# A change to a kernel

A Trainium2 kernel in raw Bass. Each change is traced through the code before it is run; then its result is given, and at the end why.

## The inputs

From the reference program:

~~~python
kernel_name = 'mk_conv_seq_d2_conv_nchw192_r2_9e36c9'
~~~

The reference program's inputs, by name, type and shape:

~~~text
x: float32 [8, 96, 64, 64]
L0_conv_plk_filter: float32 [96, 1, 17, 17]
L0_conv_bn1_gamma: float32 [96]
L0_conv_bn1_beta: float32 [96]
L0_conv_bn1_mean: float32 [96]
L0_conv_bn1_var: float32 [96]
L0_conv_pw_weight: float32 [96, 96]
L0_conv_bn2_gamma: float32 [96]
L0_conv_bn2_beta: float32 [96]
L0_conv_bn2_mean: float32 [96]
L0_conv_bn2_var: float32 [96]
L0_conv_se_w1: float32 [32, 96]
L0_conv_se_b1: float32 [32]
L0_conv_se_w2: float32 [96, 32]
L0_conv_se_b2: float32 [96]
L0_conv_gamma: float32 [1]
L1_conv_ln_g: float32 [96]
L1_conv_ln_b: float32 [96]
L1_conv_W_in: float32 [96, 384]
L1_conv_conv_w: float32 [192, 4]
L1_conv_conv_b: float32 [192]
L1_conv_W_xproj: float32 [192, 38]
L1_conv_W_dt: float32 [6, 192]
L1_conv_b_dt: float32 [192]
L1_conv_A_log: float32 [192, 16]
L1_conv_D: float32 [192]
L1_conv_W_out: float32 [192, 96]
~~~

## The kernel

This version passes the check below. Parts that the changes do not touch are left out, as marked.

~~~python
from contextlib import ExitStack
from functools import partial
import concourse.bass as bass
from concourse import mybir
F32 = mybir.dt.float32
BF16 = mybir.dt.bfloat16
ALU = mybir.AluOpType
ACT = mybir.ActivationFunctionType
AX_X = mybir.AxisListType.X
P = 128
B, C, H, W = 8, 96, 64, 64
L = H * W
# ... lines 13 to 22 left out
FCOLS = SHIFTS * 2
FROWS = 2 * K
YG = 4
NYG = H // YG
DI = 192
HALF = DI // 2
DS = 16
DR = 6
DCONV = 4
T = 1024
SL = 512
NS = L // SL
CHUNKS = L // T
HALO = DCONV - 1
XN = T + 2 * HALO
GC = P // DS
UNITS = DI // GC
HU = UNITS // 2
QN = 32 // GC
ITERS = B * CHUNKS
EXP_LN = 6
LEAD = 6
POOL_UNITS = (2, 6, 10, 18)
def upper(ap):
    return ap.bitcast(BF16)[:, 1::2]
def wait(eng, sem, count, when=True):
    if when is True or not isinstance(when, (bool, int)) or when:
        eng.wait_ge(sem, count)
def over_slices(eng, *stages):
    most = max(lead for lead, _ in stages)
    def image(b, last=False):
        for s in range(NS):
            for lead, what in stages:
                if s + lead < NS:
                    what(b, s + lead)
                elif not last:
                    what(b + 1, s + lead - NS)
    for s in range(most):
        for lead, what in stages:
            if s >= most - lead:
                what(0, s - (most - lead))
    image(0)
    with eng.Fori(1, B - 1) as b:
        image(b)
    image(B - 1, last=True)
def after(eng, sem, count):
    if not isinstance(count, int) or count > 0:
# ... lines 70 to 72 left out
def convolution(nc, d, hs):
    with ExitStack() as ctx:
        def sb(name, shape, dt=F32):
            return ctx.enter_context(nc.sbuf_tensor(name, shape, dt))
        def sem(name):
            return ctx.enter_context(nc.semaphore(name))
# ... lines 79 to 92 left out
        pw = [ctx.enter_context(nc.psum_tensor(f"pw{i}", [P, SL], F32)) for i in range(2)]
        pc = [ctx.enter_context(nc.psum_tensor(f"pc{i}", [P, SL], F32)) for i in range(CB)]
# ... lines 95 to 109 left out
        after = [range(NYG // CB * i, NYG // CB * (i + 1)) for i in range(CB)]
        with nc.Block() as block:
# ... lines 112 to 140 left out
            def evacuate_weights(eng, copy, s, buf, bank, yg, batches_before):
                if batches_before is not None:
# ... lines 143 to 171 left out
            def _(dve):
# ... lines 173 to 179 left out
                nc.vector.scalar_tensor_tensor(filt_tmp, upper(f), masks[:, 0:1], f, ALU.mult, ALU.add).then_inc(filt_step, 1)
                dve.wait_ge(filt_step, 1)
                nc.vector.scalar_tensor_tensor(f, upper(filt_tmp), masks[:, 1:2], filt_tmp, ALU.mult, ALU.add).then_inc(filt_step, 1)
# ... lines 183 to 185 left out
                nc.vector.tensor_tensor(scale[:, :], bnt[:, 1, :], bnp[:, 0, :], ALU.mult).then_inc(bn_dve, 1)
                dve.wait_ge(bn_dve, 2)
                nc.vector.tensor_tensor(bnt[:, 2, :], scale[:, :], bnp[:, 2, :], ALU.mult).then_inc(bn_dve, 1)
# ... lines 189 to 193 left out
                def batch_norm(s, buf, loads):
                    dve.wait_ge(x_in[buf], 16 * loads)
                    for c in range(CB):
                        at = s * CB + c
                        last = nc.vector.tensor_scalar(xpad[buf][:, c, :, NEAR:NEAR + XH], xraw[buf][:, c, :, :],
                                                       scale[:, bass.ds(at, 1)], shift[:, bass.ds(at, 1)], ALU.mult, ALU.add)
                    last.then_inc(x_ready, 1)
                def next_norm(i, par):
                    wait(dve, conv_done[1 - par], CB * (i + par), True)
# ... lines 203 to 239 left out
def pointwise(nc, d, hs, gate):
    with ExitStack() as ctx:
        def sb(name, shape, dt=F32):
            return ctx.enter_context(nc.sbuf_tensor(name, shape, dt))
        def sem(name):
            return ctx.enter_context(nc.semaphore(name))
# ... lines 246 to 263 left out
        pt = [ctx.enter_context(nc.psum_tensor(f"pt{i}", [P, SL], F32)) for i in range(2)]
        pp = [ctx.enter_context(nc.psum_tensor(f"pp{i}", [P, SL], F32)) for i in range(2)]
        ps = [ctx.enter_context(nc.psum_tensor(f"ps{i}", [P, SL], F32)) for i in range(2)]
# ... lines 267 to 279 left out
        loads = [(ident[:, :], d["ident"]), (wpw[:, :], d["pw_t"]), (se1[:, :], d["se_w1_t"]), (se2[:, :], d["se_w2_t"]),
                 (b1[:, :], d["se_b1"].unsqueeze(1)), (b2[:, :], d["se_b2"].unsqueeze(1)),
                 (gam[:, :], d["gamma"].partition_broadcast(C))]
        loads += [(bn[:, i:i + 1], d["bn2_" + n].unsqueeze(1)) for i, n in enumerate(("gamma", "beta", "mean", "var"))]
        with nc.Block() as block:
            @block.sync
            def _(sp):
                for dst, src in loads:
# ... lines 288 to 294 left out
            def _(pe):
                pe.wait_ge(p_in, 16 * len(loads))
# ... lines 297 to 316 left out
            def _(dve):
# ... lines 318 to 321 left out
                nc.vector.tensor_tensor(bt[:, 2:3], bt[:, 1:2], bn[:, 0:1], ALU.mult).then_inc(bn_v, 1)
                dve.wait_ge(bn_v, 2)
                nc.vector.tensor_tensor(bt[:, 1:2], bt[:, 2:3], bn[:, 2:3], ALU.mult).then_inc(bn_v, 1)
# ... lines 325 to 334 left out
                nc.vector.tensor_scalar(mean[:, :], mean[:, :], 1.0 / L, None, ALU.mult).then_inc(se_mean, 1)
                dve.wait_ge(se_sig, 1)
                nc.vector.tensor_scalar(gate[:, :], sig[:, :], gam[:, 0:1], None, ALU.mult)
            @block.scalar
            def _(act):
                act.wait_ge(p_in, 16 * len(loads))
# ... lines 341 to 355 left out
def normalise(nc, d, gate):
    RING = 8
    NM = 4
    with ExitStack() as ctx:
        def sb(name, shape, dt=F32):
            return ctx.enter_context(nc.sbuf_tensor(name, shape, dt))
        def sem(name):
            return ctx.enter_context(nc.semaphore(name))
# ... lines 364 to 376 left out
        pm = [ctx.enter_context(nc.psum_tensor(f"pm{i}", [P, SL], F32)) for i in range(NM)]
        pv = [ctx.enter_context(nc.psum_tensor(f"pv{i}", [P, SL], F32)) for i in range(NM)]
# ... lines 379 to 381 left out
        stored = [sem(f"ln_stored{i}") for i in range(RING)]
# ... lines 383 to 393 left out
        with nc.Block() as block:
            @block.sync
            def _(sp):
# ... lines 397 to 409 left out
                for r in range(RING):
                    sp.wait_ge(stored[r], 16 * (B * NS // RING))
            @block.vector
            def _(dve):
# ... lines 414 to 416 left out
                def add(b, s):
# ... lines 418 to 420 left out
                    nc.vector.scalar_tensor_tensor(x1[:, r, :], h_in[:, r, :], gate[:, bass.ds(b, 1)], x_in[:, r, :],
                                                   ALU.mult, ALU.add).then_inc(added, 1)
# ... lines 423 to 428 left out
                def gain(b, s):
                    r = s % RING
                    dve.wait_ge(scaled, NS * b + s + 1)
                    after(dve, stored[r], 16 * (NS // RING * b + s // RING))
                    nc.vector.tensor_scalar(xo[:, r, :], xs[:, r, :], lng[:, 0:1], lng[:, 1:2], ALU.mult, ALU.add).then_inc(affine, 1)
# ... lines 434 to 447 left out
            def _(act):
# ... lines 449 to 462 left out
                def store(b, s):
                    act.wait_ge(affine, NS * b + s + 1)
                    act.dma_start(xn[b, :, HALO + s * SL:HALO + (s + 1) * SL], xo[:, s % RING, :]).then_inc(stored[s % RING], 16)
                over_slices(act, (4, square), (3, invert), (0, store))
            @block.gpsimd
            def _(pool):
                def scale(b, s):
# ... lines 470 to 473 left out
                    nc.gpsimd.tensor_tensor(xs[:, r, :], xc[:, r, :], rs[:, r, :], ALU.mult).then_inc(scaled, 1)
                over_slices(pool, (0, scale))
def weights(nc, d, w):
    with ExitStack() as ctx:
        def sb(name, shape, dt=F32):
            return ctx.enter_context(nc.sbuf_tensor(name, shape, dt))
        def sem(name):
            return ctx.enter_context(nc.semaphore(name))
# ... lines 482 to 488 left out
        a_log = sb("a_log", [P, QN, UNITS])
        ident = sb("ident_w", [HALF, HALF])
        pd = [ctx.enter_context(nc.psum_tensor(f"pd{i}", [P, SL], F32)) for i in range(2)]
# ... lines 492 to 494 left out
        loads = [(w_in[:, :], d["w_in"][:, 0:DI]),
# ... lines 496 to 498 left out
        loads += [(states[i * DS:(i + 1) * DS, :], d["ident"][0:DS, 0:DS]) for i in range(3)]
        for k in range(QN):
            rows = slice(32 * k, 32 * k + 32)
            loads.append((w["gather"][rows, :], d["gather"].rearrange("(g s) n -> g s n", s=DS)[:, 0:4, 32 * k:32 * k + 32]))
            for q in range(QN):
                loads.append((a_log[rows, q, :], d["a_log"].rearrange("(g s) n -> g s n", s=DS)[:, 4 * q:4 * q + 4, :]))
        with nc.Block() as block:
            @block.sync
            def _(sp):
                for dst, src in loads:
                    sp.dma_start(dst, src).then_inc(w_loaded, 16)
            @block.scalar
            def _(act):
                act.wait_ge(w_loaded, 16 * len(loads))
# ... lines 513 to 519 left out
            def _(pe):
                pe.wait_ge(w_loaded, 16 * len(loads))
                for h in range(2):
                    nc.tensor.matmul(pd[h][0:HALF, 0:DI], wx_t[:, h * HALF:(h + 1) * HALF], wdt[:, :], start=True, stop=True).then_inc(w_prod, 1)
            @block.vector
            def _(dve):
                dve.wait_ge(w_loaded, 16 * len(loads))
                for k in range(DCONV):
                    nc.vector.tensor_tensor(w["conv"][:, k, :], w_in[:, :], taps[:, k, :], ALU.mult)
                for q in range(QN):
                    nc.vector.tensor_copy(w["spread"][:, q, :].rearrange("p (c s) -> p c s", s=4),
                                          states[:, 4 * q:4 * q + 4].unsqueeze(1).broadcast_to([3 * DS, 32, 4]))
                for h in range(2):
                    nc.vector.tensor_scalar(w["skip"][:, h, :], ident[:, :], skip[:, h:h + 1], None, ALU.mult)
                    dve.wait_ge(w_prod, h + 1)
                    nc.vector.tensor_copy(w["dt_bc"][:, h, 0:HALF], pd[h][0:HALF, 0:HALF])
                    nc.vector.tensor_copy(w["dt_bc"][:, h, HALF:P], wx[:, h, DR:])
                    nc.vector.tensor_copy(w["dt"][:, h, :], pd[h][0:HALF, HALF:DI])
def scan(nc, d, w):
    with ExitStack() as ctx:
        def sb(name, shape, dt=F32):
            return ctx.enter_context(nc.sbuf_tensor(name, shape, dt))
        def sem(name):
            return ctx.enter_context(nc.semaphore(name))
        def pair(name, make=None):
            return [(make or sem)(f"{name}{i}") for i in range(2)]
        DRIVE_LAG, SCAN_LAG, C_LAG = 1, 2, 3
        BY_POOL = POOL_UNITS
        POOL_QUADS = tuple(sorted({n % 8 // 2 for n in BY_POOL}))
        POOL_LEAD = 2
        NDA, NSLOT, NHR, NHC = 4, 3, 4, 6
        dt_rep = pair("dt_rep", lambda n: sb(n, [P, 2, T]))
        u_rep = pair("u_rep", lambda n: sb(n, [P, 2, T]))
        c_rep = [sb(f"c_rep{q}", [P, T]) for q in range(QN)]
        b_rep = {q: sb(f"b_rep{q}", [P, T]) for q in POOL_QUADS}
        stack_b = pair("stack_b", lambda n: sb(n, [3 * DS, T]))
        decay = [sb(f"decay{i}", [P, T]) for i in range(NDA)]
        drive_p = pair("drive_p", lambda n: sb(n, [P, T]))
        hring = [sb(f"hring{i}", [P, T]) for i in range(NHR)]
        hc = [sb(f"hc{i}", [P, T]) for i in range(NHC)]
        carry = sb("carry", [P, 2, UNITS])
        ends = sb("ends", [P, 3, UNITS])
        xn = sb("xn", [C, XN])
        xc = sb("xc", [HALF, 2, T])
        xa = pair("xa", lambda n: sb(n, [HALF, 2, T]))
        y_sb = sb("y_sb", [P, SL])
        soft = [sb("soft0", [P, T]), sb("soft1", [HALF, T])]
        dt_sb = pair("dt_sb", lambda n: sb(n, [HALF, T]))
        u_sb = sb("u_sb", [HALF, T])
        b3 = sb("b3", [P, 3, P])
        u_ps = [ctx.enter_context(nc.psum_tensor(f"u_ps{i}", [P, 2 * SL], F32)) for i in range(NSLOT)]
        y_ps = ctx.enter_context(nc.psum_tensor("y_ps", [P, SL], F32))
        prep_ps = ctx.enter_context(nc.psum_tensor("prep_ps", [P, SL], F32))
        zeroed = sem("zeroed")
        b_spread = sem("b_spread")
        decay_ready = sem("decay_ready")
        drive_ready = sem("drive_ready")
        pool_drive = sem("pool_drive")
        scanned = sem("scanned")
        kept = sem("kept")
        carried = sem("carried")
        c_applied = sem("c_applied")
        summed = sem("summed")
        y_ready = sem("y_ready")
        y_stored = sem("y_stored")
        xn_in = sem("xn_in")
        prep_done = sem("prep_done")
        prep_out = sem("prep_out")
        silu_done = sem("silu_done")
        soft_step = sem("soft_step")
        dt_ready = sem("dt_ready")
        u_ready = sem("u_ready")
        b_split = sem("b_split")
# ... lines 593 to 595 left out
        stack_in = pair("stack_in")
        c_in = [sem(f"c_in{q}") for q in range(QN)]
        b_in = {q: sem(f"b_in{q}") for q in POOL_QUADS}
        dt_stored = pair("dt_stored")
        u_stored = pair("u_stored")
        dt_in = pair("dt_in")
        u_in = pair("u_in")
# ... lines 603 to 611 left out
        U_AT = (8, 15)
        BSPLIT_AT = 11
        XN_AT = 2
        BC_AT, B_RAW_AT, B_SPLIT_STORE_AT, STACK_AT = 5, 7, 13, 15
        B_AT = tuple(11 + i for i in range(len(POOL_QUADS)))
        C_AT = (16, 18, 20, 22)
        DT_STORE_AT = (7, 14)
        U_STORE_AT = (9, 16)
        NG = UNITS // 8
        Y_STORE_AT = tuple(8 * (g + 1) + 2 if g < NG - 1 else UNITS for g in range(NG))
        NPD = len(BY_POOL)
        NDD = UNITS - NPD
        def by_dve(n):
            return sum(1 for m in range(n) if m not in BY_POOL)
        def by_pool(n):
            return n - by_dve(n)
        def drives(n, pn):
            return NDD * pn + by_dve(n + 1)
        def pool_drives(n, pn):
            return NPD * pn + by_pool(n + 1)
        def group(n):
            return n // 8, n % 8 // 2, n % 2
        def place(n, dr):
            g = NG * dr + n // 8
            return g % 2, g // 2 + 1
        def earlier(lag, u, n, it, dr):
            if isinstance(u, int) and u < lag:
                return None
            if n >= lag:
                return u - lag, n - lag, it, dr
            return u - lag, n - lag + UNITS, it - (1 - dr), 1 - dr
        def later(lead, u, n, it, dr):
            if n + lead < UNITS:
                return u + lead, n + lead, it, dr
            return u + lead, n + lead - UNITS, it + dr, 1 - dr
        def run(eng, *tasks):
            for kind, pn in (("conv", 0), ("prep", 0), ("conv", 1)):
                for m in range(UNITS):
                    for has, what in tasks:
                        if has == kind:
                            what(m, pn, 0, pn)
            for n in range(LEAD):
                for kind, what in tasks:
                    if kind == "front":
                        what(n, n, 0, 0)
            with eng.Fori(0, ITERS) as it:
                for dr in range(2):
                    p = 2 * it + dr
                    for m in range(UNITS):
                        n = m + LEAD
                        where = (n, it, dr) if n < UNITS else (n - UNITS, it + dr, 1 - dr)
                        for kind, what in tasks:
                            if kind == "front":
                                what(UNITS * p + n, *where)
                            elif kind == "back":
                                what(m, p, it, dr)
                            elif kind == "prep":
                                what(m, p + 1, it + dr, 1 - dr)
                            else:
                                what(m, p + 2, it + 1, dr)
                    for kind, what in tasks:
                        if kind == "back":
                            what(UNITS, p, it, dr)
        with nc.Block() as block:
            @block.sync
            def _(sp):
                def ready(*counts):
                    return [c if isinstance(c, int) else sp.snap(sp.to_reg(c)) for c in counts]
# ... lines 680 to 683 left out
                def load_dt(u, n, it, dr):
                    pn = 2 * it + dr
                    stored, free = ready(16 * 3 * (pn + 1), u - 8)
                    if n == 0:
                        sp.wait_ge(dt_stored[0], stored)
                    if n == 8:
                        sp.wait_ge(dt_stored[1], stored)
                    wait(sp, decay_ready, free, not isinstance(u, int) or u >= 16)
                    r, _ = place(n, dr)
                    sp.dma_start(dt_rep[r][:, :, :].rearrange("p b t -> p (b t)"), rows_by_four(d["dt_scr"][dr], n // 8)).then_inc(dt_in[r], 16)
                def load_u(u, n, it, dr):
                    pn = 2 * it + dr
                    was = earlier(9, u, n, it, dr)
                    first = isinstance(u, int) and u < 16
                    counts = (0, 0) if first else (drives(was[1], 2 * was[2] + was[3]), pool_drives(was[1], 2 * was[2] + was[3]))
                    stored, dve_free, pool_free = ready(16 * 3 * (pn + 1), *counts)
                    if n == 0:
                        sp.wait_ge(u_stored[0], stored)
                    if n == 8:
                        sp.wait_ge(u_stored[1], stored)
                    wait(sp, drive_ready, dve_free, not first)
                    wait(sp, pool_drive, pool_free, not first)
                    r, _ = place(n, dr)
                    sp.dma_start(u_rep[r][:, :, :].rearrange("p b t -> p (b t)"), rows_by_four(d["u_scr"][dr], n // 8)).then_inc(u_in[r], 16)
                def front(u, n, it, dr):
                    if isinstance(u, int) and u == 0:
# ... lines 710 to 715 left out
                def conv(m, pn, it, dr):
                    if m == XN_AT:
                        it = it if isinstance(it, int) else it % ITERS
                        wait(sp, prep_done, NPREP * (pn - 1) + 4, not isinstance(pn, int) or pn > 0)
                        sp.dma_start(xn[:, :], d["xn_scr"][it // CHUNKS, :, bass.ds(tokens(it, dr), XN)]).then_inc(xn_in, 16)
                def prep(m, pn, it, dr):
                    first = isinstance(pn, int)
                    bc = d["bc_scr"][dr]
                    if m == BC_AT:
                        out, = ready(NPREP * pn + 6)
                        sp.wait_ge(prep_out, out)
                        sp.dma_start(bc, soft[0][HALF:P, :]).then_inc(bc_stored, 16)
                    if m == B_RAW_AT:
                        stored, free = ready(16 * (pn + 1), 16 * pn)
                        sp.wait_ge(bc_stored, stored)
                        wait(sp, b_split_stored, free, pn)
                        sp.dma_start(b3[:, 0, :], bc[0:DS, :].rearrange("s (g c) -> (s g) c", c=P)).then_inc(b_raw_in, 16)
                    if m == B_SPLIT_STORE_AT:
                        made, = ready(2 * (pn + 1))
                        sp.wait_ge(b_split, made)
                        sp.dma_start(d["split_scr"][dr].rearrange("i p c -> p i c"), b3[:, :, :]).then_inc(b_split_stored, 16)
                    if m == STACK_AT:
                        stored, free = ready(16 * (pn + 1), NDD * (pn - 1))
                        wait(sp, b_spread, free, not first)
                        sp.wait_ge(b_split_stored, stored)
                        sp.dma_start(stack_b[dr][:, :], d["split_scr"][dr].rearrange("i (s g) c -> (i s) (g c)", s=DS)).then_inc(stack_in[dr], 16)
                    for k, q in enumerate(POOL_QUADS):
                        if m == B_AT[k]:
                            last = max(n for n in BY_POOL if n % 8 // 2 == q)
                            free, = ready(pool_drives(last, pn - 1))
                            wait(sp, pool_drive, free, not first)
                            sp.dma_start(b_rep[q][:, :], bc[4 * q:4 * q + 4, :].unsqueeze(0).broadcast_to([32, 4, T])).then_inc(b_in[q], 16)
                    for q in range(QN):
                        if m == C_AT[q]:
                            free, = ready(UNITS * (pn - 1) + 8 * (NG - 1) + 2 * q + 2)
                            wait(sp, c_applied, free, not first)
                            sp.dma_start(c_rep[q][:, :], bc[DS + 4 * q:DS + 4 * q + 4, :].unsqueeze(0).broadcast_to([32, 4, T])).then_inc(c_in[q], 16)
                    for h in range(2):
                        if m == DT_STORE_AT[h]:
                            made, free = ready(2 * pn + h + 1, UNITS * (pn - 1))
                            sp.wait_ge(dt_ready, made)
                            wait(sp, decay_ready, free, not first)
                            for j in range(3):
                                block = 3 * h + j
                                sp.dma_start(d["dt_scr"][dr][block // 2, :, block % 2, :], dt_sb[h][32 * j:32 * j + 32, :]).then_inc(dt_stored[h], 16)
                        if m == U_STORE_AT[h]:
                            made, dve_free, pool_free = ready(2 * pn + h + 1, NDD * (pn - 1), NPD * (pn - 1))
                            sp.wait_ge(u_ready, made)
                            wait(sp, drive_ready, dve_free, not first)
                            wait(sp, pool_drive, pool_free, not first)
# ... lines 766 to 768 left out
                def back(m, p, it, dr):
                    if m in Y_STORE_AT:
                        g = Y_STORE_AT.index(m)
                        made, = ready(NG * p + g + 1)
# ... lines 773 to 778 left out
                                             y_sb[at:at + 32, :]).then_inc(y_stored, 16)
                run(sp, ("front", front), ("prep", prep), ("conv", conv), ("back", back))
                LAST = 2 * ITERS
                sp.wait_ge(y_stored, 16 * 4 * NG * LAST)
                sp.wait_ge(xn_in, 16 * (LAST + 2))
                sp.wait_ge(b_raw_in, 16 * (LAST + 1))
                sp.wait_ge(stack_in[0], 16 * (ITERS + 1))
                for q in range(QN):
                    sp.wait_ge(c_in[q], 16 * (LAST + 1))
                for q in POOL_QUADS:
                    sp.wait_ge(b_in[q], 16 * (LAST + 1))
                for h in range(2):
                    sp.wait_ge(dt_stored[h], 16 * 3 * (LAST + 1))
                    sp.wait_ge(u_stored[h], 16 * 3 * (LAST + 1))
                dt_loads = (UNITS * LAST + LEAD + 7) // 8 + 1
                u_loads = (UNITS * LAST + LEAD + 5) // 8 + 1
                for r in range(2):
                    sp.wait_ge(dt_in[r], 16 * len(range(r, dt_loads, 2)))
                    sp.wait_ge(u_in[r], 16 * len(range(r, u_loads, 2)))
            @block.tensor
            def _(pe):
                def front(u, n, it, dr):
                    if (was := earlier(DRIVE_LAG, u, n, it, dr)) is None:
                        return
                    v, nv, itv, drv = was
                    if nv in BY_POOL:
                        return
                    g, q, b = group(nv)
                    if nv == 0:
                        pe.wait_ge(stack_in[drv], 16 * (itv + 1))
                    wait(pe, scanned, v - NSLOT + 1, not isinstance(v, int) or v >= NSLOT)
                    for i in range(2):
                        sl = slice(i * SL, (i + 1) * SL)
                        mm = nc.tensor.matmul(u_ps[nv % NSLOT][:, sl], w["spread"][:, q, :], upper(stack_b[drv][:, sl]), start=True, stop=True)
                    mm.then_inc(b_spread, 1)
                def back(m, p, it, dr):
                    if m == UNITS:
                        return
                    g = m // 8
                    if m % 2:
                        n0 = m - 1
                        pe.wait_ge(c_applied, UNITS * p + n0 + 2)
                        if n0 % 8 == 0:
                            pe.wait_ge(y_ready, NG * p + g)
                        for n in (n0, n0 + 1):
                            _, q, b = group(n)
                            for i in range(2):
                                at = 32 * (2 * b + i)
                                last = nc.tensor.matmul(y_ps[at:at + 32, :], w["gather"][:, :], hc[n % NHC][:, i * SL:(i + 1) * SL],
                                                        start=(q == 0), stop=(q == QN - 1))
                        last.then_inc(summed, 2)
                    if m % 8 == SKIP_AT:
                        for b in range(2):
                            h, j = divmod(2 * g + b, 3)
                            for i in range(2):
                                at = 32 * (2 * b + i)
                                nc.tensor.matmul(y_ps[at:at + 32, :], w["skip"][:, h, 32 * j:32 * j + 32],
                                                 xa[dr][:, h, i * SL:(i + 1) * SL], start=False, stop=False)
                def product(k, pn, it, dr):
                    if k < 4 * DCONV:
# ... lines 839 to 842 left out
                        if tap == 0:
                            wait(pe, prep_out, NPREP * pn + g, not isinstance(pn, int) or pn + g > 0)
                        at = s * SL + (tap if dr == 0 else 2 * HALO - tap)
                        mm = nc.tensor.matmul(prep_ps[0:HALF, :], w["conv"][:, tap, h * HALF:(h + 1) * HALF],
                                              xn[:, at:at + SL], start=(tap == 0), stop=(tap == DCONV - 1))
                        if tap == DCONV - 1:
                            mm.then_inc(prep_done, 1)
# ... lines 850 to 852 left out
                    if part == 0:
                        pe.wait_ge(silu_done, pn + 1)
                        pe.wait_ge(prep_out, NPREP * pn + 4 + g)
                    mat, rows = (w["dt"], HALF) if h else (w["dt_bc"], P)
                    mm = nc.tensor.matmul(prep_ps[0:rows, :], mat[:, part, :], xa[dr][:, part, s * SL:(s + 1) * SL],
                                          start=(part == 0), stop=(part == 1))
                    if part == 1:
                        mm.then_inc(prep_done, 1)
                def conv(m, pn, it, dr):
                    for k, at in enumerate(CONV_AT):
                        if at == m:
                            product(k, pn, it, dr)
                def prep(m, pn, it, dr):
                    for k, at in enumerate(DT_AT):
                        if at == m:
                            product(4 * DCONV + k, pn, it, dr)
                run(pe, ("front", front), ("back", back), ("prep", prep), ("conv", conv))
            @block.scalar
            def _(act):
                def front(u, n, it, dr):
                    g, q, b = group(n)
                    by_pool_here = n in BY_POOL
                    places = NSLOT if by_pool_here else NDA
                    wait(act, scanned, u - places + 1, not isinstance(u, int) or u >= places)
                    if n == CARRY_AT:
                        act.wait_ge(kept, u - CARRY_AT)
                    r, loads = place(n, dr)
                    if n % 8 == 0:
                        act.wait_ge(dt_in[r], 16 * (NG * it + loads))
                    col = (2 * g + b) * QN + q
                    to = u_ps[n % NSLOT] if by_pool_here else decay[by_dve(n) % NDA]
                    nc.scalar.activation(to[:, :], dt_rep[r][:, b, :], ACT.Exp, scale=w["a"][:, col:col + 1]).then_inc(decay_ready, 1)
                    if n == CARRY_AT:
                        _, _, itv, drv = earlier(CARRY_AT + 1, u, n, it, dr)
                        at = drv * UNITS + (itv % CHUNKS) // (CHUNKS - 1) * ((2 - drv) * UNITS)
                        nc.scalar.copy(carry[:, drv, :], ends[:, :, :].rearrange("p d n -> p (d n)")[:, bass.ds(at, UNITS)]).then_inc(carried, 1)
                    if (was := earlier(NDA, u, n, it, dr)) is not None:
                        v, nv, itv, drv = was
                        if nv == 0:
                            wait(act, carried, 2 * itv + drv, not isinstance(v, int))
                        end = T - 1 if drv == 0 else 0
                        act.wait_ge(scanned, v + 1)
                        nc.scalar.copy(ends[:, drv, nv:nv + 1], hring[nv % NHR][:, end:end + 1]).then_inc(kept, 1)
                def conv(m, pn, it, dr):
                    if m in CONV_OUT:
                        g = CONV_OUT.index(m)
                        h, s = divmod(g, 2)
                        wait(act, silu_done, pn, pn)
                        act.wait_ge(prep_done, NPREP * pn + g + 1)
                        nc.scalar.activation(xc[:, h, s * SL:(s + 1) * SL], prep_ps[0:HALF, :], ACT.Identity,
                                             bias=w["conv_b"][:, h:h + 1]).then_inc(prep_out, 1)
                def prep(m, pn, it, dr):
                    if m == SILU_AT:
                        wait(act, y_ready, NG * (pn - 1), pn)
                        wait(act, u_ready, 2 * (pn - 1), pn)
# ... lines 908 to 910 left out
                    for h in range(2):
                        if m in DT_OUT[h]:
                            s = DT_OUT[h].index(m)
                            act.wait_ge(prep_done, NPREP * pn + 4 + 2 * h + s + 1)
                            if s == 0:
                                wait(act, u_ready, 2 * pn + h - 1, not isinstance(pn, int))
                                wait(act, dt_stored[h], 48 * pn, pn)
                            sl = slice(s * SL, (s + 1) * SL)
                            if h == 0:
                                if s == 0:
                                    wait(act, bc_stored, 16 * pn, pn)
                                nc.scalar.copy(soft[0][HALF:P, sl], prep_ps[HALF:P, :])
                            nc.scalar.activation(soft[h][0:HALF, sl], prep_ps[0:HALF, :], ACT.Abs, bias=w["dt_b"][:, h:h + 1])
                            nc.scalar.activation(dt_sb[h][:, sl], prep_ps[0:HALF, :], ACT.Relu, bias=w["dt_b"][:, h:h + 1]).then_inc(prep_out, 1)
                            if s == 1:
                                act.wait_ge(prep_out, NPREP * pn + 4 + 2 * h + 2)
                                nc.scalar.activation(soft[h][0:HALF, :], soft[h][0:HALF, :], ACT.Exp, scale=-1.0).then_inc(soft_step, 1)
                                act.wait_ge(soft_step, 2 * (2 * pn + h) + 1)
                                nc.scalar.activation(soft[h][0:HALF, :], soft[h][0:HALF, :], ACT.Ln, bias=1.0).then_inc(soft_step, 1)
                def back(n, p, it, dr):
                    if n == 0 or n % 8:
                        return
                    g = n // 8 - 1
                    act.wait_ge(summed, NHC + UNITS * p + n)
                    act.wait_ge(y_stored, 64 * (NG * p + g))
                    nc.scalar.copy(y_sb[:, :], y_ps[:, :]).then_inc(y_ready, 1)
                act.wait_ge(zeroed, 1)
                load_exp_ln(nc)
                run(act, ("back", back), ("front", front), ("prep", prep), ("conv", conv))
            @block.vector
            def _(dve):
                nc.vector.memset(ends[:, 0:2, :], 0.0).then_inc(carried, 1)
                nc.vector.memset(carry[:, :, :], 0.0).then_inc(summed, NHC)
                nc.vector.memset(ends[:, 2, :], 0.0).then_inc(zeroed, 1)
                dve.wait_ge(zeroed, 1)
                def drive(v, nv, itv, drv):
                    if nv in BY_POOL:
                        return
                    g, q, b = group(nv)
                    slot = u_ps[nv % NSLOT]
                    r, loads = place(nv, drv)
                    if nv % 8 == 0:
                        dve.wait_ge(u_in[r], 16 * (NG * itv + loads))
                    dve.wait_ge(b_spread, drives(nv, 2 * itv + drv))
                    nc.vector.tensor_tensor(slot[:, :], slot[:, :], u_rep[r][:, b, :], ALU.mult).then_inc(drive_ready, 1)
                def scan_unit(v, nv, itv, drv):
                    dve.wait_ge(decay_ready, v + 1)
                    wait(dve, c_applied, v - NHR + 1, not isinstance(v, int) or v >= NHR)
                    wait(dve, kept, v - NHR + 1, not isinstance(v, int) or v >= NHR)
                    if nv == 0:
                        wait(dve, carried, 2 * itv + drv, not isinstance(v, int))
                    step = 1 if drv == 0 else -1
                    slot = u_ps[nv % NSLOT]
                    if nv in BY_POOL:
                        dve.wait_ge(pool_drive, pool_drives(nv, 2 * itv + drv))
                        factor, term = slot, drive_p[by_pool(nv) % 2]
                    else:
                        dve.wait_ge(drive_ready, drives(nv, 2 * itv + drv))
                        factor, term = decay[by_dve(nv) % NDA], slot
                    nc.vector.tensor_tensor_scan(hring[nv % NHR][:, ::step], factor[:, ::step], term[:, ::step],
                                                 carry[:, drv, nv:nv + 1], ALU.mult, ALU.add).then_inc(scanned, 1)
                def front(u, n, it, dr):
                    if (was := earlier(DRIVE_LAG, u, n, it, dr)) is not None:
                        drive(*was)
                    if (was := earlier(SCAN_LAG, u, n, it, dr)) is not None:
                        scan_unit(*was)
                run(dve, ("front", front))
            @block.gpsimd
            def _(pool):
                def drive(v, nv, itv, drv):
                    if nv not in BY_POOL:
                        return
                    g, q, b = group(nv)
                    r, loads = place(nv, drv)
                    k = by_pool(nv)
                    pool.wait_ge(u_in[r], 16 * (NG * itv + loads))
                    pool.wait_ge(b_in[q], 16 * (2 * itv + drv + 1))
                    was = BY_POOL[k - 2] if k >= 2 else BY_POOL[k - 2] - UNITS
                    wait(pool, scanned, v - (nv - was) + 1, not isinstance(v, int) or v >= nv - was)
                    nc.gpsimd.tensor_tensor(drive_p[k % 2][:, :], u_rep[r][:, b, :], b_rep[q][:, :], ALU.mult).then_inc(pool_drive, 1)
                def front(u, n, it, dr):
                    drive(*later(POOL_LEAD, u, n, it, dr))
                    if (was := earlier(C_LAG, u, n, it, dr)) is None:
                        return
                    v, nv, itv, drv = was
                    q = group(nv)[1]
                    if nv < 8 and nv % 2 == 0:
                        pool.wait_ge(c_in[q], 16 * (2 * itv + drv + 1))
                    pool.wait_ge(scanned, v + 1)
                    pool.wait_ge(summed, v + 1)
                    nc.gpsimd.tensor_tensor(hc[nv % NHC][:, :], hring[nv % NHR][:, :], c_rep[q][:, :],
                                            ALU.mult).then_inc(c_applied, 1)
                def prep(m, pn, it, dr):
                    for h in range(2):
# ... lines 1005 to 1007 left out
                        if m == U_AT[h]:
                            pool.wait_ge(dt_ready, 2 * pn + h + 1)
                            pool.wait_ge(silu_done, pn + 1)
                            wait(pool, u_stored[1 - h], 48 * (pn + h), not isinstance(pn, int) or h > 0)
                            nc.gpsimd.tensor_tensor(u_sb[:, :], dt_sb[h][:, :], xa[dr][:, h, :], ALU.mult).then_inc(u_ready, 1)
                    if m == BSPLIT_AT:
                        pool.wait_ge(b_raw_in, 16 * (pn + 1))
                        nc.gpsimd.tensor_tensor(b3[:, 1, :], b3[:, 0, :], upper(b3[:, 0, :]), ALU.subtract).then_inc(b_split, 1)
                        pool.wait_ge(b_split, 2 * pn + 1)
                        nc.gpsimd.tensor_tensor(b3[:, 2, :], b3[:, 1, :], upper(b3[:, 1, :]), ALU.subtract).then_inc(b_split, 1)
                run(pool, ("front", front), ("prep", prep))
def output(nc, d):
    with ExitStack() as ctx:
        def sb(name, shape, dt=F32):
            return ctx.enter_context(nc.sbuf_tensor(name, shape, dt))
        def sem(name):
            return ctx.enter_context(nc.semaphore(name))
        R = 4
# ... lines 1026 to 1035 left out
        pz = [ctx.enter_context(nc.psum_tensor(f"pz{i}", [P, 2 * SL], F32)) for i in range(2)]
        po = [ctx.enter_context(nc.psum_tensor(f"po{i}", [P, SL], F32)) for i in range(NO)]
# ... lines 1038 to 1046 left out
        with nc.Block() as block:
            @block.sync
            def _(sp):
                sp.dma_start(w_z[:, :], d["w_in"][:, DI:2 * DI]).then_inc(o_weights, 16)
                sp.dma_start(w_out[:, :, :], d["w_out"]).then_inc(o_weights, 16)
                def load(b, s):
# ... lines 1053 to 1055 left out
                    sl = slice(s * SL, (s + 1) * SL)
                    for t, src in ((yf, d["y_scr"][0]), (yb, d["y_scr"][1])):
                        sp.dma_start(t[:, r, :, :], src[b, :, sl].rearrange("(h c) t -> c h t", h=2)).then_inc(o_loaded[r], 16)
# ... lines 1059 to 1102 left out
            def _(dve):
                def multiply(b, s):
# ... lines 1105 to 1108 left out
                    nc.vector.tensor_tensor(yg[:, r, :, :], ys[:, r, :, :], sz[:, r, :, :], ALU.mult).then_inc(gated, 1)
                over_slices(dve, (0, multiply))
def mixer_weights(nc, ctx):
    shapes = {"conv": ([HALF, DCONV, DI], F32), "dt_bc": ([HALF, 2, P], F32), "dt": ([HALF, 2, HALF], F32),
              "a": ([P, UNITS], F32),
              "spread": ([3 * DS, QN, P], BF16), "gather": ([P, 32], F32),
              "conv_b": ([HALF, 2], F32), "dt_b": ([HALF, 2], F32), "skip": ([HALF, 2, HALF], F32)}
    return {n: ctx.enter_context(nc.sbuf_tensor("w_" + n, s, t)) for n, (s, t) in shapes.items()}
def vision_mixer_kernel(nc, d):
# ... lines 1118 to 1124 left out
    with nc.sbuf_tensor("gate", [C, B], F32) as gate:
        with nc.sbuf_tensor("hs", [P, C * B * XH], F32) as hs:
# ... lines 1127 to 1129 left out
    with ExitStack() as ctx:
        w = mixer_weights(nc, ctx)
# ... lines 1132 to 1134 left out
def layout(inputs):
# ... lines 1136 to 1175 left out
    d["a_log"] = f["L1_conv_A_log"].reshape(UNITS, P).T
# ... lines 1177 to 1180 left out
    spread = np.zeros((3, 32, QN, GC, DS), np.float32)
    gather = np.zeros((GC, DS, QN, 32), np.float32)
    for r in range(32):
        spread[:, r, r // GC, r % GC, :] = 1.0
        gather[r % GC, :, r // GC, r] = 1.0
    d["spread"] = spread.reshape(HALF, QN * P)
# ... lines 1187 to 1201 left out
~~~

## The check

Each version is built for the chip and then run in the instruction-level simulator with its race detector on. The run must end, and the outputs must be finite and agree with the reference within bounds. A version can fail by a data race, a semaphore race, a deadlock, NaN or inf, wrong values, a read of memory that it has not written, or a refusal by the build. The simulator fills memory that was never written with NaN and refuses most reads of bytes that still belong to an earlier tile.

## Change 1, to the kernel above

~~~diff
--- before.py
+++ after.py
@@ -42,7 +42,7 @@
 ITERS = B * CHUNKS
 EXP_LN = 6
 LEAD = 6
-POOL_UNITS = (2, 6, 10, 18)
+POOL_UNITS = (2, 6, 10, 14, 18, 22)
 def upper(ap):
     return ap.bitcast(BF16)[:, 1::2]
 def wait(eng, sem, count, when=True):
~~~

### Trace

1. One hunk: `POOL_UNITS` goes from (2, 6, 10, 18) to (2, 6, 10, 14, 18, 22). It reaches `BY_POOL`, `POOL_QUADS`, `B_AT`, `NPD`, `NDD`, `by_dve`, `by_pool`, the rings `decay` (4), `drive_p` (2) and `u_ps` (3), buffer `b_rep`, and semaphores `pool_drive`, `drive_ready`, `b_spread`, `b_in`.

2. Sizes. UNITS = 192/8 = 24. `n % 8 // 2` gives 1, 3, 1, 3, 1, 3, so `POOL_QUADS` stays (1, 3) and no buffer or bank is added. `NPD` = 6 and `NDD` = 18; they were 4 and 20.

3. Does the `drive_p` ring still line up? Index is `by_pool(nv) % 2`; 6 per direction is even, so it continues across directions. For k = 0, `was` = 18 - 24 = -6, distance 8; for k = 1, 22 - 24 = -2, distance 8; for k = 2, 10 - 2 = 8. The wait `scanned >= v - 8 + 1` covers the unit that last used the slot. That ring holds.

4. PSUM slots: `u_ps[nv % NSLOT]`, with 24 divisible by 3. For pool units 14 and 22, ScalarE writes the exponential there after `scanned >= u - 2`, which proves unit u-3 scanned. PE skips these units, and its own writes wait `v - NSLOT + 1`. The slots stay exclusive.

5. Does the reload of `b_rep[3]` hang? `last` is now 22, so SP at m = 12 waits `pool_drive >= 6*pn`, the drive of unit 22. GpSimd issues it at front n = 20, m = 14. To get there it needs units up to 17 scanned, and group 2 of `u_rep`, which must be loaded before unit 16. SP's prep jobs behind m = 12 are the split store at 13, the store at 14, the stack at 15 and the C loads from 16; they feed the next direction. GpSimd's `U_AT[1]` is at m = 15, after the drive. ScalarE's back at m = 8 needs `y_stored` only up to the preceding group. Printed lines show no cycle; the body of SP's `front` is left out.

6. Counts: `drives(n, pn)` = 18*pn + by_dve(n+1), matching one `drive_ready` and one `b_spread` per DVE unit. `stack_b` reuse waits 18*(pn-1), the spreads of all earlier uses of that buffer. These agree.

7. The `decay` ring: ScalarE writes `decay[by_dve(n) % NDA]`, guarded by `wait(act, scanned, u - places + 1, ...)` with places = 4. At u = 3, by_dve(3) = 2, slot 2. Unit 4 takes 3, unit 5 takes 0, last used by unit 0 at distance 5; `scanned >= 2` covers it. In mid direction, unit 12 has by_dve = 9, slot 1; the last user was unit 7 (by_dve 5), covered by `scanned >= 9`.

8. End of the direction: unit 19 has 14, slot 2; unit 20 has 15, slot 3; unit 21 has 16, slot 0; unit 23 has 17, slot 1. Next direction restarts: unit 24 (n = 0) slot 0, unit 25 (n = 1) slot 1. The old 20 per direction was a multiple of 4; 18 leaves remainder 2.

9. Is unit 21 scanned before unit 24 writes slot 0? ScalarE waits `scanned >= 21`, proving units 0 to 20. VectorE's `tensor_tensor_scan` for 21 reads `decay[0]` and is increment number 22. For unit 25 the wait is `scanned >= 22`, while slot 1 belongs to unit 23, increment 24.

10. Does another wait supply the order? Keeping ends at front 24 concerns v = 20 and waits `scanned >= 21`; at front 23 it waits 20. ScalarE's last back before this, m = 16, waits `summed >= 6 + 16`, which includes the initial 6 and so proves only 16 units. Any `prep_done` awaited at m = 17 comes from PE after its front 23, whose scan wait is `23 - 1 - 2 = 20`. PE at front 24 waits at most 21. `dt_in` for unit 24 depends on `decay_ready`, not on the scan of 21. `kept` trails by four units. Nothing reaches 22, still less 24. The Trainium skill's architecture page says engines run in parallel and synchronize only through semaphores, so the ScalarE write and VectorE read are unordered.

11. The pair first occurs at the change from direction 0 to 1 in the first iteration, and recurs each change. An overwrite could also give finite wrong scans, but the missing order exists on every schedule and the detector should report it first. No earlier hang or memory fault was found. The forecast is a data race on `decay[0]` or `decay[1]`.

Verdict before the run: it fails with a data race (chance of passing: 3 in 100).

### Result

The version failed with a data race.

~~~text
RaceCondition: Single-core race (core 0)
WRITE(decay0) without proper synchronization with prior op READ(decay0) which is DVE instruction #729, but this WRITE is only synchronized with DVE instructions through #728.
Prior Instruction I-5245 : DVE TensorScalarPtr wait:S[drive_ready]>=R[DVE_tmp_5228] out=[dt.float32@hring1_set:[[1024, 128], [1, 1024]]] in=[dt.float32@decay0_set:[[1024, 128], [1, 1024]], dt.float32@carry_set+21:[[48, 128], [1, 1]], dt.float32@u_ps0_set:[[1024, 128], [1, 1024]]] op0=AluOpType.mult reverse0=False op1=AluOpType.add reverse1=False apply_transpose=False is_tensor_scalar_addr=False is_scalar_tensor_tensor=True is_tensor_tensor_scan=True negate_second_output=False  update:S[scanned]++1
Current Instruction I-4664 : ACT Activation wait:S[dt_in1]>=R[Activation_tmp_4591] out=[dt.float32@decay0_set:[[1024, 128], [1, 1024]]] in=[dt.float32@dt_rep1_set:[[2048, 128], [1, 1024]], 0, dt.float32@w_a_set:[[24, 128], [1, 1]], 0] func=ActivationFunctionType.Exp  update:S[decay_ready]++1
~~~

## Trying a fix

Steps 8 and 9 found this: the DVE read is unit 21 (`carry_set+21`), scan #729; the ACT write, waiting on `dt_in1`, is unit 24. Both pick `decay0`, ordered through #728. Writer and reader must continue the ring across directions; adding `NDD * dr` does so without more buffers or stricter waits.

~~~diff
--- before.py
+++ after.py
@@ -881,5 +881,5 @@
                         act.wait_ge(dt_in[r], 16 * (NG * it + loads))
                     col = (2 * g + b) * QN + q
-                    to = u_ps[n % NSLOT] if by_pool_here else decay[by_dve(n) % NDA]
+                    to = u_ps[n % NSLOT] if by_pool_here else decay[(NDD * dr + by_dve(n)) % NDA]
                     nc.scalar.activation(to[:, :], dt_rep[r][:, b, :], ACT.Exp, scale=w["a"][:, col:col + 1]).then_inc(decay_ready, 1)
                     if n == CARRY_AT:
@@ -967,5 +967,5 @@
                     else:
                         dve.wait_ge(drive_ready, drives(nv, 2 * itv + drv))
-                        factor, term = decay[by_dve(nv) % NDA], slot
+                        factor, term = decay[(NDD * drv + by_dve(nv)) % NDA], slot
                     nc.vector.tensor_tensor_scan(hring[nv % NHR][:, ::step], factor[:, ::step], term[:, ::step],
                                                  carry[:, drv, nv:nv + 1], ALU.mult, ALU.add).then_inc(scanned, 1)
~~~

Unit 24 now takes slot 2, last used by unit 19, and unit 25 slot 3, last used by unit 20; `scanned >= 21` and `scanned >= 22` cover them. Two directions make 36 DVE units, a multiple of 4, so the ring also closes at the next iteration. Both sides use the same index, and no buffer or count changes. The remaining risk is a hang or race through a left-out line; the printed waits for units 14 and 22 look sound. Chance of passing: 90 in 100.

The patched version passed the check.

The pass confirms the cause and the order at every reuse of `decay` that the run reached; it was not run on a chip. The patch cures the fault: the same offset on both sides makes each reuse at least four DVE units apart, as the wait assumes. It adds no wait and gives up nothing of the change. The pass also clears the forecast's doubt over a hang in left-out lines, for the simulated run.

## Why change 1 failed

`wait(act, scanned, u - places + 1, ...)` with places = 4 proves the scans up to unit u-4 only, so a `decay` buffer may be reused no sooner than four units later. Before the change `NDD` was 20, a multiple of `NDA`, so the index ran on across directions and kept that distance.

A chip could be harmed as well: the Trainium skill's architecture page calls unsynced concurrent access to the same memory a real hazard. The exponential could replace factors that the scan is still reading (not run).

The trace in hindsight. Steps 8 and 9 decided it. Step 10 is false in "PE after its front 23, whose scan wait is `23 - 1 - 2 = 20`": at front 23 the unit is 22, now in `BY_POOL`, so PE returns with no wait, which gives even less order. Step 5 is false in "needs units up to 17 scanned": `drive` precedes the C product in GpSimd's `front`, so before unit 22's drive the latest product needed is front 19's, of unit 16. Its list of SP's prep jobs behind m = 12 also omits the second u store, at m = 16 by `U_STORE_AT = (9, 16)`. Step 5 rests partly on SP's left-out `front`. The race report did not settle freedom from deadlock, but the patched version keeps all six pool units and ran to its end. The `decay[1]` pair, unit 23 against unit 25, has the same fault, though the message does not name it. In the patched version unit 25 takes slot 3, last used by unit 20, which 22 scans cover.

To carry over. When a change alters how many units per direction use a ring whose index restarts each direction, check that the count is a multiple of the ring size. Otherwise compare the reuse distance across the restart with the distance that the guard's wait assumes.
